# A change to a kernel

A Trainium2 kernel in raw Bass. Each change is traced through the code before it is run; then its result is given, and at the end why.

## The inputs

From the reference program:

~~~python
kernel_name = 'mk_vit_tower_cls_d1_tok_img512_r4_51b2c3'
~~~

The reference program's inputs, by name, type and shape:

~~~text
x: float32 [64, 3, 96, 96]
cls_tok: float32 [1, 1, 128]
L0_tok_w: float32 [128, 768]
L0_tok_b: float32 [128]
L0_attn_Wq: float32 [128, 128]
L0_attn_Wk: float32 [128, 128]
L0_attn_Wv: float32 [128, 128]
L0_attn_Wb: float32 [8, 128]
L0_attn_mixing: float32 [8, 128]
L0_attn_Wd: float32 [128, 128]
L0_attn_bd: float32 [128]
L0_ffn_g1: float32 [128, 8]
L0_ffn_g2: float32 [8, 128, 8]
L0_ffn_W1: float32 [8, 8, 128, 256]
L0_ffn_b1: float32 [8, 8, 256]
L0_ffn_W2: float32 [8, 8, 256, 128]
L0_ffn_b2: float32 [8, 8, 128]
~~~

## The kernel

This version passes the check below. Parts that the changes do not touch are left out, as marked.

~~~python
from contextlib import ExitStack
import concourse.bass as bass
from concourse import mybir
P = 128
IMAGES = 64
PATCHES = 36
TOK = PATCHES + 1
D = 128
K_CHUNKS = 3 * 16 * 16 // P
HEADS = 8
DH = D // HEADS
T = IMAGES * TOK
TILES = -(-T // P)
TP = TILES * P
LAST = T - (TILES - 1) * P
GROUP = 8
GROUPS_OF_IMAGES = IMAGES // GROUP
GP = GROUP * PATCHES
GT = GROUP * TOK
PAIRS = IMAGES // 2
PT = 2 * TOK
HS = HEADS * TOK
NG = 8
NE = 8
EXPERTS = NG * NE
HID = 2 * D
PICKS = 4
EXPERT_TILES = T * PICKS // P + EXPERTS
SLOTS = EXPERT_TILES * P
RING = 6
SPLITS = 3
EPS = 1e-5
SCALE = (D / HEADS) ** -0.5
MID = T // 2
LOW = -3.0e38
C_TOKW = 0
C_Q = C_TOKW + K_CHUNKS * P
C_K = C_Q + D
C_V = C_K + D
C_D = C_V + D
C_R = C_D + D
C_B = C_R + NG + EXPERTS
# ... lines 43 to 47 left out
C_ALL = C_BD + 1
# ... lines 49 to 53 left out
FP16 = mybir.dt.float16
I32 = mybir.dt.int32
ds = bass.ds
def build(nc, patches, small, w1_dram, w2_dram, b2_dram, out):
    assert T * PICKS % P == 0 and EXPERT_TILES % RING == 0 and PAIRS % 2 == 0 and GROUPS_OF_IMAGES % 2 == 0
    with ExitStack() as ctx:
# ... lines 60 to 63 left out
        bank = [ctx.enter_context(nc.psum_tensor(f"bank{i}", [P, 512], F32)) for i in range(8)]
# ... lines 65 to 67 left out
        w1 = sb("w1", [P, EXPERTS * HID])
        w2 = sb("w2", [P, EXPERTS * HID])
        b2 = sb("b2", [EXPERTS, D])
        wp = sb("wp", [P, C_ALL])
# ... lines 72 to 74 left out
        earlier = sb("earlier", [P, P], BF16)
        ones_b = sb("ones_b", [P, P], BF16)
        ones_f = sb("ones_f", [P, EXPERTS])
        eps = sb("eps", [P, 1])
        iota8 = sb("iota8", [P, NE])
        iota_slot = sb("iota_slot", [P, P], FP16)
        iota_tile = sb("iota_tile", [P, EXPERT_TILES], FP16)
        tile_no = sb("tile_no", [P, 2])
        tok_val = sb("tok_val", [P, TILES])
# ... lines 84 to 87 left out
        def at(shape, dt=F32):
            n = 1
            for s in shape[1:]:
                n *= s
            words = n if dt in (F32, I32) else -(-n // 2)
            a = arena[0:shape[0], used[0]:used[0] + words]
            used[0] += words
            assert used[0] <= arena_words, used[0]
            if dt != F32:
                a = a.bitcast(dt)
            if len(shape) > 2:
                names = "abcd"[:len(shape) - 1]
                a = a.rearrange("p (" + " ".join(names) + ") -> p " + " ".join(names),
                                **{k: s for k, s in zip(names, shape[1:])})
            return a
        xnT = at([P, T])
        qT = at([P, TP])
        kT = at([P, T])
        used_ab = used[0]
        x_sb = w2[:, 0:K_CHUNKS * GP * GROUPS_OF_IMAGES].rearrange("p (g c n) -> p g c n", c=K_CHUNKS, n=GP)
        bias_parts = w1[0:HEADS, 0:SPLITS * T // 2].bitcast(BF16).rearrange("p (s t) -> p s t", s=SPLITS)
        squares = at([P, GT])
        spread = at([P, GT])
        inv = at([P, GT])
        cb_f = at([HEADS, GT])
        cb_r = at([HEADS, GT])
        cb_m = at([HEADS, GT])
# ... lines 115 to 117 left out
        km = at([P, 2, 2, HS])
        bias_row = at([SPLITS, 2, HEADS * PT], BF16)
        v_sb = at([P, 2, 2, D])
        e_sb = at([P, 2, HEADS, 64])
        top = at([P, 2, HEADS])
        total = at([P, 2, HEADS])
        inv_total = at([P, 2, HEADS])
# ... lines 125 to 127 left out
        ctxT = sb("ctxT", [P, PT])
# ... lines 129 to 136 left out
        tile_expert = at([1, 2 * P], I32)
# ... lines 138 to 165 left out
        cmp = at([P, EXPERTS])
        e_col = at([P, 2])
        pos_f = at([P, TILES, PICKS])
# ... lines 169 to 176 stand in the diff
        xgT = at([P, 2, P])
        hid = at([P, 2, HID])
        hidT = at([P, 2, 2, P])
        y_sb = at([P, RING, D])
        used[0] = used_c
        pos_now = at([P, 2, PICKS], I32)
        y_got = at([P, 2, PICKS, D])
        c_now = at([P, 2, 2, EXPERTS])
        cT = at([EXPERTS, 2, P])
        acc = at([P, 2, D])
        S = {n: sem(n) for n in """
# ... lines 188 to 194 stand in the diff
            route gap_ready exp_ready mask_ready rank_mm c_ready share_ready step_c ecol_ready erow_mm tiles_known
            onehot_done table_mm table_done rank_read
            idx_copied x_turned xT_done hidden_mm hidden_done hidden_turned relu_done y_mm y_done
            pos_copied c_copied c_turned cT_done b2_mm base_done acc_step acc_done""".split()}
        gathered = [sem(f"gathered{r}") for r in range(RING)]
        y_stored = [sem(f"y_stored{r}") for r in range(RING)]
# ... lines 201 to 205 left out
        def steps(eng, n, lag, step, ahead=0):
            first = (lag + 3) // 2 * 2
            last = n - ahead - (n - ahead - first) % 2
            for i in range(first):
                step(i, i % 2, i, n)
            if last > first:
                with_loop(eng, first, last, 2, lambda i: (step(i, 0, None, n), step(i + 1, 1, None, n)))
            for i in range(last, n + lag):
                step(i, i % 2, i, n)
        def with_loop(eng, a, b, stride, body):
            with eng.Fori(a // stride, b // stride, 1) as n:
                body(n * stride)
        def live(known, lag, n):
# ... lines 219 to 224 stand in the diff
            sp.dma_start(wp[:, :], small).then_inc(S["small_loaded"], 16)
            for g in range(2):
                sp.dma_start(x_sb[:, g], patches[g]).then_inc(x_loaded[g], 16)
            with sp.Fori(1, GROUPS_OF_IMAGES // 2, 1) as turn:
                g = turn * 2
                for r in range(2):
                    sp.wait_ge(x_loaded[r], g * 8)
# ... lines 232 to 252 stand in the diff
            with sp.Fori(0, (TILES - 1) // 2, 1) as turn:
                i = turn * 2
                store_xn(i, 0)
                store_xn(i + 1, 1)
            store_xn(TILES - 1, 0)
# ... lines 258 to 264 stand in the diff
                i = turn * 2
                for r in range(2):
                    sp.wait_ge(S["acc_done"], i + r + 1)
                    sp.dma_start(rows[ds((i + r) * P, P)], acc[:, r]).then_inc(out_stored[r], 16)
            sp.wait_ge(S["acc_done"], TILES)
            sp.dma_start(rows[(TILES - 1) * P:T], acc[0:LAST, 0]).then_inc(out_stored[0], 16)
            sp.wait_ge(out_stored[0], 16 * (TILES // 2 + 1))
            sp.wait_ge(out_stored[1], 16 * (TILES // 2))
        @block.gpsimd
        def _(pool):
# ... lines 275 to 295 left out
            g.iota(tok_val[:, 0:TILES - 1], pattern=[[P, TILES - 1]], base=-MID, channel_multiplier=1,
                   allow_small_or_imprecise_dtypes=True)
# ... lines 298 to 321 stand in the diff
                n_c[0] += 1
                ins.then_inc(S["step_c"], 1)
# ... lines 324 to 342 left out
            def gather(j, r, again):
# ... lines 344 to 346 left out
                g.indirect_dma_start(xg[:, r], None, xn_dram, bass.IndirectOffsetOnAxis(idx_now[:, r:r + 1], 0)
                                     ).then_inc(gathered[r], 16)
# ... lines 349 to 354 left out
            for r in range(RING):
                pool.wait_ge(y_stored[r], 16 * (EXPERT_TILES // RING))
# ... lines 357 to 370 left out
        @block.scalar
        def _(act):
# ... lines 373 to 420 stand in the diff
                             ).then_inc(S["h_rowed"], 1)
            steps(act, TILES, 0, rows_of_h)
            act.wait_ge(S["var_ready"], 1)
            s.activation(sd2, var2, ACT.Sqrt, bias=eps[:, :]).then_inc(S["spread2_done"], 1)
            def rows_of_xn(i, r, known, n):
                act.wait_ge(S["xn_turned"], i + 1)
                if past(known, 2):
                    act.wait_ge(S["logit_mm"], i - 1)
                s.activation(xnT2[:, r], bank[2 + r][:, 0:P], ACT.Copy).then_inc(S["xnT_done"], 1)
            steps(act, TILES, 0, rows_of_xn)
# ... lines 431 to 452 stand in the diff
            def biases(i, r, known, n):
                if live(known, 0, n):
                    if past(known, 2):
# ... lines 456 to 461 left out
                    s.activation(cT[:, r], bank[r][0:EXPERTS, 0:P], ACT.Copy).then_inc(S["cT_done"], 1)
            steps(act, TILES, 0, biases)
        @block.tensor
        def _(pe):
# ... lines 466 to 515 stand in the diff
                        last = t.matmul(scores, ones_b[0:SPLITS, 0:64],
                                        bias_row[:, r].rearrange("s (h a t) -> s h a t", h=HEADS, a=2)[:, :, a],
# ... lines 518 to 548 stand in the diff
                            last = t.matmul(bank[4 + h % 2][64 * a:64 * a + TOK, (h // 2) * DH:(h // 2 + 1) * DH],
# ... lines 550 to 561 stand in the diff
                if past(known, 2):
                    pe.wait_ge(S["h_rowed"], i - 1)
# ... lines 564 to 583 left out
            for k in range(len(rank)):
                n = min(per, regions - k * per)
                t.matmul(rank[k][:, 0:n * EXPERTS], earlier[:, :], seen[:, k * per:k * per + n], start=True, stop=False,
                         skip_group_check=True)
            for j in range(TILES):
                for k in range(len(rank)):
                    a, b = max(j + 1, k * per), min(regions, (k + 1) * per)
                    if a < b:
                        last = t.matmul(rank[k][:, (a - k * per) * EXPERTS:(b - k * per) * EXPERTS], ones_b[:, :],
                                        seen[:, j].unsqueeze(1).to_broadcast([P, b - a, EXPERTS]),
                                        start=False, stop=(j == TILES - 1), skip_group_check=True)
            last.then_inc(S["rank_mm"], 1)
            pe.wait_ge(S["ecol_ready"], 1)
# ... lines 597 to 657 stand in the diff
                if past(known, 2):
                    pe.wait_ge(S["cT_done"], i - 1)
# ... lines 660 to 666 left out
        def _(dve):
            v = nc.vector
            dve.wait_ge(S["small_loaded"], 16)
            dve.wait_ge(S["consts_made"], 1)
            v.tensor_copy(hT[:, 0:T].rearrange("p (b t) -> p b t", t=TOK)[:, :, 0],
# ... lines 672 to 737 stand in the diff
                    last.then_inc(S["xs_copied"], 1)
                    dve.wait_ge(S["exped"], p + 1)
                    v.tensor_reduce(total[:, r], e_sb[:, r, :, 0:TOK], AX.X, ALU.add
                                    ).then_inc(S["summed"], 1)
# ... lines 742 to 762 stand in the diff
                        dve.wait_ge(S["h_turned"], i - 1)
                    v.tensor_copy(hs[:, r], hT[:, ds(i * P, P)]).then_inc(S["hs_copied"], 1)
                if live(known, 1, n):
# ... lines 766 to 775 left out
            v.tensor_scalar(mean2, mean2, 0.5, None, ALU.mult).then_inc(S["var_step"], 1)
# ... lines 777 to 779 left out
            v.tensor_scalar(var2, var2, 1.0 / D, None, ALU.mult).then_inc(S["var_ready"], 1)
# ... lines 781 to 831 left out
            v.tensor_tensor(gap[:, 1], best[:, 1, 1], best[:, 1, 0], ALU.subtract).then_inc(S["gap_ready"], 1)
# ... lines 833 to 847 left out
            for a in range(2):
                for b in range(2):
                    sh2 = share[:, 1, b, :].rearrange("p (i a) -> p i a", a=2)[:, :, a]
                    last = v.tensor_tensor(wk[:, :, a, b], share[:, 0, a, 0:TILES], sh2, ALU.mult)
# ... lines 852 to 869 left out
            for k in range(-(-TILES // per)):
                n = min(per, TILES - k * per)
                last = v.tensor_tensor(prod[:, k * per:k * per + n].rearrange("p i g e -> p i (g e)"),
# ... lines 873 to 892 left out
            link(v.tensor_copy(hi_f, hi_i))
            link(v.scalar_tensor_tensor(out=lo_f, in0=hi_f, scalar=-float(P), in1=pos_f, op0=ALU.mult, op1=ALU.add))
# ... lines 895 to 912 stand in the diff
            dve.wait_ge(S["c_ready"], 1)
            def idx_copy(j, slot):
# ... lines 915 to 934 stand in the diff
            with dve.Fori(2, EXPERT_TILES // RING - 1, 1) as it:
                for slot in range(RING):
                    expert(it * RING + slot, slot % 2, None, EXPERT_TILES, slot, it)
            for j in range(EXPERT_TILES - RING, EXPERT_TILES + 3):
                expert(j, j % 2, j, EXPERT_TILES, j % RING, j // RING)
            for r in range(RING):
                dve.wait_ge(y_stored[r], 16 * (EXPERT_TILES // RING))
            def pos_copy(i, r):
                v.tensor_copy(pos_now[:, r], pos_i[:, ds(i, 1)].rearrange("p i k -> p (i k)")).then_inc(S["pos_copied"], 1)
            pos_copy(0, 0)
            pos_copy(1, 1)
            def combine(i, r, known, n):
# ... lines 947 to 952 left out
                dve.wait_ge(y_fetched[r], (i - r) * 8 * PICKS + 16 * PICKS)
                for k in range(PICKS):
                    ins = v.scalar_tensor_tensor(out=acc[:, r], in0=y_got[:, r, k],
                                                 scalar=weight[:, ds(i, 1), k], in1=acc[:, r], op0=ALU.mult, op1=ALU.add)
                    if k < PICKS - 1:
                        ins.then_inc(S["acc_step"], 1)
                        dve.wait_ge(S["acc_step"], i * (PICKS - 1) + k + 1)
# ... lines 960 to 971 left out
def kernel(x, cls_tok, L0_tok_w, L0_tok_b, L0_attn_Wq, L0_attn_Wk, L0_attn_Wv, L0_attn_Wb, L0_attn_mixing, L0_attn_Wd,
# ... lines 973 to 985 left out
        a(L0_tok_b).reshape(D, 1), a(cls_tok).reshape(D, 1), a(L0_attn_bd).reshape(D, 1)], axis=1)
    w1 = a(L0_ffn_W1).reshape(EXPERTS, D, HID).transpose(1, 0, 2).reshape(D, EXPERTS * HID)
    w2 = a(L0_ffn_W2).reshape(EXPERTS, 2, P, D).transpose(2, 0, 1, 3).reshape(P, EXPERTS * HID)
# ... lines 989 to 997 left out
~~~

## The check

Each version is built for the chip and then run in the instruction-level simulator with its race detector on. The run must end, and the outputs must be finite and agree with the reference within bounds. A version can fail by a data race, a semaphore race, a deadlock, NaN or inf, wrong values, a read of memory that it has not written, or a refusal by the build. The simulator fills memory that was never written with NaN and refuses most reads of bytes that still belong to an earlier tile.

## Change 1, to the kernel above

~~~diff
--- before.py
+++ after.py
@@ -169,8 +169,8 @@
         hi_i = at([P, TILES, PICKS], I32)
         hi_f = at([P, TILES, PICKS])
         lo_f = at([P, TILES, PICKS])
-        onehot_slot = at([P, PICKS, P], FP16)
-        onehot_tile = at([P, PICKS, EXPERT_TILES], FP16)
+        onehot_slot = at([P, 2, PICKS, P], FP16)
+        onehot_tile = at([P, 2, PICKS, EXPERT_TILES], FP16)
         used[0] = used_c
         idx_now = at([P, RING], I32)
         xg = at([P, RING, D])
@@ -188,7 +188,8 @@
             small_loaded b2_loaded w1_loaded w2_loaded bias_stored xn_stored_a xn_stored_b out_stored_a out_stored_b
             x_loaded_a x_loaded_b bias_loaded_a bias_loaded_b
             identity_made consts_made pool_step cls_placed
-            embed_mm h_placed center_mm squared var_mm spread_done inv_done xn_done qk_mm q_done k_done bias_split split_step
+            embed_mm h_placed center_mm squared var_mm spread_done inv_done xn_done qk_mm q_done k_done
+            bias_scaled high_done high_left middle_done middle_left bias_split
             xs_copied qs_copied km_done score_mm v_mm v_done maxed lessened exped summed inverted probs_done
             probs_turned pT_done context_mm ctx_copied context_turned ctxT_done project_mm h_added pads_done
             hs_copied h_turned h_rowed stat_done var_step var_ready spread2_done inv2_done xn_rowed xn_turned xnT_done logit_mm logit_done
@@ -219,6 +220,34 @@
             return known is None or 0 <= known - lag < n
         def past(known, m):
             return known is None or known >= m
+        def ahead_by_lag(eng, lags):
+            for name, lag in lags.items():
+                eng.sem_inc(S[name], lag)
+        def expert_steps(eng, step, lags):
+            deep = max(lags)
+            low = min(lags)
+            def turn_of(turn, known):
+                j0 = turn * RING
+                if known is None or known >= RING:
+                    count = RING + deep - low
+                    _, e = nc.values_load_multi_w_load_instructions(
+                        tile_expert[0:1, ds(j0 - deep, count)], engines=(eng.engine,), min_val=0, max_val=EXPERTS - 1)
+                    first = -deep
+                elif known == 0:
+                    count = RING - low
+                    _, e = nc.values_load_multi_w_load_instructions(
+                        tile_expert[0:1, 0:count], engines=(eng.engine,), min_val=0, max_val=EXPERTS - 1)
+                    first = 0
+                for slot in range(RING):
+                    k = None if known is None else known + slot
+                    if k is not None and k >= EXPERT_TILES + deep:
+                        break
+                    mine = [e[slot - lag - first] if 0 <= slot - lag - first < len(e) else None for lag in lags]
+                    step(j0 + slot, slot % 2, k, EXPERT_TILES, slot, turn, *mine)
+            turn_of(0, 0)
+            with eng.Fori(1, EXPERT_TILES // RING, 1) as it:
+                turn_of(it, None)
+            turn_of(EXPERT_TILES // RING, EXPERT_TILES)
         block = ctx.enter_context(nc.Block())
         @block.sync
         def _(sp):
@@ -232,21 +261,26 @@
                     sp.dma_start(x_sb[:, ds(g + r, 1)], patches[ds(g + r, 1)].rearrange("g p c n -> p g c n")
                                  ).then_inc(x_loaded[r], 16)
             sp.dma_start(b2[:, :], b2_dram).then_inc(S["b2_loaded"], 16)
-            sp.wait_ge(S["bias_split"], GROUPS_OF_IMAGES)
+            sp.wait_ge(S["bias_split"], GROUPS_OF_IMAGES + 2)
             for s in range(SPLITS):
                 sp.dma_start(bias_dram[s], bias_parts[:, s]).then_inc(S["bias_stored"], 16)
             sp.wait_ge(S["bias_stored"], 16 * SPLITS)
+            pieces = PAIRS // 2
+            piece = EXPERTS * HID // pieces
+            def load_weights(k):
+                sp.dma_start(w1[:, ds(k * piece, piece)], w1_dram[:, ds(k * piece, piece)]).then_inc(S["w1_loaded"], 16)
+                sp.dma_start(w2[:, ds(k * piece, piece)], w2_dram[:, ds(k * piece, piece)]).then_inc(S["w2_loaded"], 16)
             for r in range(2):
                 sp.dma_start(bias_row[:, r].rearrange("s (h t) -> s h t", h=HEADS),
                              bias_dram[:, :, r * PT:(r + 1) * PT]).then_inc(bias_loaded[r], 16)
-            sp.dma_start(w1[:, :], w1_dram).then_inc(S["w1_loaded"], 16)
-            sp.dma_start(w2[:, :], w2_dram).then_inc(S["w2_loaded"], 16)
+            load_weights(0)
             with sp.Fori(1, PAIRS // 2, 1) as turn:
                 p = turn * 2
                 for r in range(2):
                     sp.wait_ge(S["score_mm"], p + r - 1)
                     sp.dma_start(bias_row[:, r].rearrange("s (h t) -> s h t", h=HEADS),
                                  bias_dram[:, :, ds((p + r) * PT, PT)]).then_inc(bias_loaded[r], 16)
+                load_weights(turn)
             def store_xn(i, r):
                 sp.wait_ge(S["xn_rowed"], i + 1)
                 sp.dma_start(xn_dram[ds(i * P, P)], xn_row[:, r]).then_inc(xn_stored[r], 16)
@@ -258,7 +292,7 @@
             with sp.Fori(0, EXPERT_TILES // RING, 1) as turn:
                 j = turn * RING
                 for r in range(RING):
-                    sp.wait_ge(S["y_done"], j + r + 1)
+                    sp.wait_ge(S["y_done"], j + r + 1 + 3)
                     sp.dma_start(y_dram[ds((j + r) * P, P)], y_sb[:, r]).then_inc(y_stored[r], 16)
             rows = out.rearrange("b s d -> (b s) d")
             with sp.Fori(0, (TILES - 1) // 2, 1) as turn:
@@ -298,24 +332,25 @@
             g.iota(tok_val[0:LAST, TILES - 1:TILES], pattern=[[P, 1]], base=(TILES - 1) * P - MID, channel_multiplier=1,
                    allow_small_or_imprecise_dtypes=True).then_inc(S["consts_made"], 1)
             mix = wp[:, C_MIX:C_MIX + HEADS].unsqueeze(2).to_broadcast([P, HEADS, TOK])
+            def mix_keys(p, r):
+                for a in range(2):
+                    last = g.tensor_tensor(
+                        km[:, r, a].rearrange("p (h s) -> p h s", h=HEADS),
+                        kT[:, ds(p * PT + a * TOK, TOK)].unsqueeze(1).to_broadcast([P, HEADS, TOK]), mix, ALU.mult)
+                last.then_inc(S["km_done"], 1)
+            pool.wait_ge(S["bias_split"], GROUPS_OF_IMAGES + 2)
+            pool.wait_ge(S["k_done"], GROUPS_OF_IMAGES + 2)
+            mix_keys(0, 0)
             def attend(p, r, known, n):
-                if live(known, 0, n):
-                    if known == 0:
-                        pool.wait_ge(S["k_done"], GROUPS_OF_IMAGES)
-                        pool.wait_ge(S["bias_split"], GROUPS_OF_IMAGES)
-                    if past(known, 2):
-                        pool.wait_ge(S["score_mm"], p - 1)
-                    for a in range(2):
-                        last = g.tensor_tensor(
-                            km[:, r, a].rearrange("p (h s) -> p h s", h=HEADS),
-                            kT[:, ds(p * PT + a * TOK, TOK)].unsqueeze(1).to_broadcast([P, HEADS, TOK]), mix, ALU.mult)
-                    last.then_inc(S["km_done"], 1)
-                if live(known, 1, n):
-                    pool.wait_ge(S["inverted"], p)
-                    e = e_sb[:, 1 - r, :, 0:TOK]
-                    g.tensor_tensor(e, e, inv_total[:, 1 - r].unsqueeze(2).to_broadcast([P, HEADS, TOK]), ALU.mult
-                                    ).then_inc(S["probs_done"], 1)
-            steps(pool, PAIRS, 1, attend)
+                if known is None or known + 1 < n:
+                    if past(known, 1):
+                        pool.wait_ge(S["score_mm"], p)
+                    mix_keys(p + 1, 1 - r)
+                pool.wait_ge(S["inverted"], p + 1)
+                e = e_sb[:, r, :, 0:TOK]
+                g.tensor_tensor(e, e, inv_total[:, r].unsqueeze(2).to_broadcast([P, HEADS, TOK]), ALU.mult
+                                ).then_inc(S["probs_done"], 1)
+            steps(pool, PAIRS, 0, attend, ahead=1)
             pool.wait_ge(S["share_ready"], 1)
             n_c = [0]
             def link(ins):
@@ -373,48 +408,44 @@
             s = nc.scalar
             act.wait_ge(S["small_loaded"], 16)
             act.wait_ge(S["consts_made"], 1)
+            ahead_by_lag(act, {"spread_done": 1, "q_done": 2})
             def embed(i, r, known, n):
                 if live(known, 0, n):
                     act.wait_ge(S["embed_mm"], i + 1)
                     s.activation(hT[:, ds(i * GT, GT)].rearrange("p (b t) -> p b t", t=TOK)[:, :, 1:TOK],
                                  bank[0][:, 0:GP].rearrange("p (b t) -> p b t", t=PATCHES), ACT.Identity,
                                  bias=wp[:, C_TOKB:C_TOKB + 1]).then_inc(S["h_placed"], 1)
-                if live(known, 1, n):
-                    act.wait_ge(S["var_mm"], i)
-                    if past(known, 2):
-                        act.wait_ge(S["inv_done"], i - 1)
-                    s.activation(spread, bank[3][:, 0:GT], ACT.Sqrt, bias=eps[:, :]).then_inc(S["spread_done"], 1)
                 if live(known, 2, n):
-                    act.wait_ge(S["qk_mm"], i - 1)
+                    act.wait_ge(S["qk_mm"], i + 1)
                     s.activation(qT[:, ds((i - 2) * GT, GT)], bank[4][:, 0:GT], ACT.Copy, scale=SCALE
                                  ).then_inc(S["q_done"], 1)
+                if live(known, 1, n):
+                    act.wait_ge(S["var_mm"], i + 1)
+                    s.activation(spread, bank[3][:, 0:GT], ACT.Sqrt, bias=eps[:, :]).then_inc(S["spread_done"], 1)
                 if live(known, 0, n):
                     act.wait_ge(S["center_mm"], i + 1)
                     s.activation(squares, bank[1 + r][:, 0:GT], ACT.Square).then_inc(S["squared"], 1)
             steps(act, GROUPS_OF_IMAGES, 2, embed)
+            ahead_by_lag(act, {"v_done": 1, "pT_done": 1, "ctxT_done": 3})
             def attend(p, r, known, n):
-                if live(known, 0, n):
-                    act.wait_ge(S["lessened"], p + 1)
-                    s.activation(e_sb[:, r, :, 0:TOK], e_sb[:, r, :, 0:TOK], ACT.Exp).then_inc(S["exped"], 1)
+                if live(known, 3, n):
+                    act.wait_ge(S["context_turned"], p + 1)
+                    s.activation(ctxT[:, :].rearrange("p (a t) -> p a t", a=2),
+                                 bank[6][:, 0:P].rearrange("p (a t) -> p a t", a=2)[:, :, 0:TOK], ACT.Copy
+                                 ).then_inc(S["ctxT_done"], 1)
                 if live(known, 1, n):
-                    act.wait_ge(S["v_mm"], p)
-                    if past(known, 3):
-                        act.wait_ge(S["context_mm"], p - 2)
+                    act.wait_ge(S["v_mm"], p + 1)
                     s.activation(v_sb[:, 1 - r], bank[2][:, 0:2 * D].rearrange("p (a d) -> p a d", a=2), ACT.Copy
                                  ).then_inc(S["v_done"], 1)
-                    act.wait_ge(S["probs_turned"], p)
+                    act.wait_ge(S["probs_turned"], p + 1)
                     s.activation(pT[:, 1 - r],
                                  bank[3][:, :].rearrange("p (h a t) -> p h a t", h=4, a=2)[:, :, :, 0:TOK],
                                  ACT.Copy).then_inc(S["pT_done"], 1)
-                if live(known, 3, n):
-                    act.wait_ge(S["context_turned"], p - 2)
-                    if past(known, 4):
-                        act.wait_ge(S["project_mm"], p - 3)
-                    s.activation(ctxT[:, :].rearrange("p (a t) -> p a t", a=2),
-                                 bank[6][:, 0:P].rearrange("p (a t) -> p a t", a=2)[:, :, 0:TOK], ACT.Copy
-                                 ).then_inc(S["ctxT_done"], 1)
+                if live(known, 0, n):
+                    act.wait_ge(S["lessened"], p + 1)
+                    s.activation(e_sb[:, r, :, 0:TOK], e_sb[:, r, :, 0:TOK], ACT.Exp).then_inc(S["exped"], 1)
             steps(act, PAIRS, 3, attend)
-            act.wait_ge(S["h_added"], PAIRS)
+            act.wait_ge(S["h_added"], PAIRS + 3)
             def rows_of_h(i, r, known, n):
                 act.wait_ge(S["h_turned"], i + 1)
                 s.activation(h_tok[:, ds(i, 1)].rearrange("p i d -> p (i d)"), bank[r][:, 0:P], ACT.Copy
@@ -431,22 +462,18 @@
             act.wait_ge(S["gap_ready"], 1)
             s.activation(egap, gap, ACT.Exp).then_inc(S["exp_ready"], 1)
             act.wait_ge(S["tiles_known"], 1)
-            def expert(j, r, known, n):
+            ahead_by_lag(act, {"relu_done": 2})
+            def expert(j, r, known, n, slot, turn, e):
                 if live(known, 0, n):
                     act.wait_ge(S["x_turned"], j + 1)
-                    if past(known, 2):
-                        act.wait_ge(S["hidden_mm"], j - 1)
                     s.activation(xgT[:, r], bank[r][:, 0:P], ACT.Copy).then_inc(S["xT_done"], 1)
                 if live(known, 2, n):
-                    e = act.value_load(tile_expert[0:1, ds(j - 2, 1)], min_val=0, max_val=EXPERTS - 1)
-                    act.wait_ge(S["hidden_turned"], j - 1)
-                    if past(known, 4):
-                        act.wait_ge(S["y_mm"], j - 3)
+                    act.wait_ge(S["hidden_turned"], j + 1)
                     for half in range(2):
                         last = s.activation(hidT[:, r, half], bank[4 + r][:, half * P:half * P + P], ACT.Relu,
                                             bias=wp[:, ds(C_B1 + 2 * e + half, 1)])
                     last.then_inc(S["relu_done"], 1)
-            steps(act, EXPERT_TILES, 2, expert)
+            expert_steps(act, expert, [2])
             act.wait_ge(S["c_ready"], 1)
             for r in range(RING):
                 act.wait_ge(y_stored[r], 16 * (EXPERT_TILES // RING))
@@ -466,50 +493,39 @@
             t = nc.tensor
             pe.wait_ge(S["small_loaded"], 16)
             pe.wait_ge(S["consts_made"], 1)
+            ahead_by_lag(pe, {"var_mm": 1, "qk_mm": 2})
+            pe.wait_ge(S["cls_placed"], 1)
             def embed(i, r, known, n):
                 if live(known, 0, n):
                     pe.wait_ge(x_loaded[r], (i - r) * 8 + 16)
-                    if past(known, 1):
-                        pe.wait_ge(S["h_placed"], i)
                     for c in range(K_CHUNKS):
                         last = t.matmul(bank[0][:, 0:GP], wp[:, C_TOKW + c * P:C_TOKW + (c + 1) * P],
                                         x_sb[:, ds(i, 1), c].rearrange("p g n -> p (g n)"),
                                         start=(c == 0), stop=(c == K_CHUNKS - 1))
                     last.then_inc(S["embed_mm"], 1)
+                if live(known, 2, n):
+                    pe.wait_ge(S["xn_done"], i)
+                    xn = xnT[:, ds((i - 2) * GT, GT)]
+                    t.matmul(bank[4][:, 0:GT], wp[:, C_Q:C_Q + D], xn, start=True, stop=True)
+                    t.matmul(bank[5][:, 0:GT], wp[:, C_K:C_K + D], xn, start=True, stop=True)
+                    t.matmul(bank[6][0:HEADS, 0:GT], wp[:, C_B:C_B + HEADS], xn, start=True, stop=True
+                             ).then_inc(S["qk_mm"], 1)
                 if live(known, 1, n):
                     pe.wait_ge(S["squared"], i)
-                    if past(known, 2):
-                        pe.wait_ge(S["spread_done"], i - 1)
                     t.matmul(bank[3][:, 0:GT], average[:, :], squares, start=True, stop=True).then_inc(S["var_mm"], 1)
-                if live(known, 2, n):
-                    pe.wait_ge(S["xn_done"], i - 1)
-                    if past(known, 3):
-                        pe.wait_ge(S["q_done"], i - 2)
-                        pe.wait_ge(S["k_done"], i - 2)
-                        pe.wait_ge(S["bias_split"], i - 2)
-                    xg_ = xnT[:, ds((i - 2) * GT, GT)]
-                    t.matmul(bank[4][:, 0:GT], wp[:, C_Q:C_Q + D], xg_, start=True, stop=True)
-                    t.matmul(bank[5][:, 0:GT], wp[:, C_K:C_K + D], xg_, start=True, stop=True)
-                    t.matmul(bank[6][0:HEADS, 0:GT], wp[:, C_B:C_B + HEADS], xg_, start=True, stop=True
-                             ).then_inc(S["qk_mm"], 1)
                 if live(known, 0, n):
                     pe.wait_ge(S["h_placed"], i + 1)
-                    if past(known, 2):
-                        pe.wait_ge(S["xn_done"], i - 1)
-                    else:
-                        pe.wait_ge(S["cls_placed"], 1)
                     t.matmul(bank[1 + r][:, 0:GT], center[:, :], hT[:, ds(i * GT, GT)], start=True, stop=True
                              ).then_inc(S["center_mm"], 1)
             steps(pe, GROUPS_OF_IMAGES, 2, embed)
-            pe.wait_ge(S["q_done"], GROUPS_OF_IMAGES)
-            pe.wait_ge(S["k_done"], GROUPS_OF_IMAGES)
+            pe.wait_ge(S["q_done"], GROUPS_OF_IMAGES + 2)
+            pe.wait_ge(S["k_done"], GROUPS_OF_IMAGES + 2)
+            ahead_by_lag(pe, {"v_mm": 1, "probs_turned": 1, "context_mm": 2, "context_turned": 3, "project_mm": 3})
             def attend(p, r, known, n):
                 if live(known, 0, n):
                     pe.wait_ge(S["qs_copied"], p + 1)
                     pe.wait_ge(S["km_done"], p + 1)
                     pe.wait_ge(bias_loaded[r], (p - r) * 8 + 16)
-                    if past(known, 2):
-                        pe.wait_ge(S["lessened"], p - 1)
                     for a in range(2):
                         scores = bank[r][64 * a:64 * a + 64, 0:HS]
                         t.matmul(scores, qs[:, r, a], km[:, r, a], start=True, stop=False)
@@ -518,31 +534,26 @@
                                         start=False, stop=True)
                     last.then_inc(S["score_mm"], 1)
                 if live(known, 3, n):
-                    pe.wait_ge(S["ctx_copied"], p - 2)
-                    if past(known, 4):
-                        pe.wait_ge(S["ctxT_done"], p - 3)
+                    pe.wait_ge(S["ctx_copied"], p)
                     t.transpose(bank[6][:, 0:P], ctx_sb[:, :], ident[:, :]).then_inc(S["context_turned"], 1)
+                if live(known, 2, n):
+                    pe.wait_ge(S["pT_done"], p)
                 if live(known, 1, n):
                     pe.wait_ge(S["xs_copied"], p)
-                    if past(known, 2):
-                        pe.wait_ge(S["v_done"], p - 1)
                     for a in range(2):
                         last = t.matmul(bank[2][:, a * D:(a + 1) * D], xs[:, 1 - r, a],
                                         wp[:, C_V:C_V + D], start=True, stop=True)
                     last.then_inc(S["v_mm"], 1)
                     pe.wait_ge(S["probs_done"], p)
-                    if past(known, 2):
-                        pe.wait_ge(S["pT_done"], p - 1)
-                    if past(known, 3):
-                        pe.wait_ge(S["ctx_copied"], p - 2)
                     for h in range(0, HEADS, 2):
                         last = t.transpose(bank[3][:, h * 64:h * 64 + P],
                                            e_sb[:, 1 - r, h:h + 2].rearrange("p h s -> p (h s)"), ident[:, :])
                     last.then_inc(S["probs_turned"], 1)
+                if live(known, 3, n):
+                    pe.wait_ge(S["ctxT_done"], p + 1)
+                    t.matmul(bank[7][:, 0:PT], wp[:, C_D:C_D + D], ctxT[:, :], start=True, stop=True
+                             ).then_inc(S["project_mm"], 1)
                 if live(known, 2, n):
-                    if known is not None and known > n:
-                        pe.wait_ge(S["pT_done"], p - 1)
-                        pe.wait_ge(S["ctx_copied"], p - 2)
                     for a in range(2):
                         for h in range(HEADS):
                             o = 64 * (h % 2)
@@ -550,12 +561,6 @@
                                             pT[o:o + TOK, r, h // 2, a],
                                             v_sb[o:o + TOK, r, a, h * DH:(h + 1) * DH], start=True, stop=True)
                     last.then_inc(S["context_mm"], 1)
-                if live(known, 3, n):
-                    pe.wait_ge(S["ctxT_done"], p - 2)
-                    if past(known, 4):
-                        pe.wait_ge(S["h_added"], p - 3)
-                    t.matmul(bank[7][:, 0:PT], wp[:, C_D:C_D + D], ctxT[:, :], start=True, stop=True
-                             ).then_inc(S["project_mm"], 1)
             steps(pe, PAIRS, 3, attend)
             def rows_of_h(i, r, known, n):
                 pe.wait_ge(S["hs_copied"], i + 1)
@@ -597,61 +602,42 @@
             for c in range(2):
                 last = t.matmul(bank[3][0:1, c * P:(c + 1) * P], e_col[:, c:c + 1], ident[:, :], start=True, stop=True)
             last.then_inc(S["erow_mm"], 1)
-            def table(i, first, final, known):
+            def table(i, r, known, n):
+                pe.wait_ge(S["onehot_done"], i + 1)
                 for k in range(PICKS):
-                    pe.wait_ge(S["onehot_done"], i * PICKS + k + 1)
-                    t.matmul(bank[4][:, 0:EXPERT_TILES], onehot_slot[:, k], onehot_tile[:, k],
-                             start=(first and k == 0), stop=(final and k == PICKS - 1), skip_group_check=True
-                             ).then_inc(S["table_mm"], 1)
-            table(0, True, False, 0)
-            with pe.Fori(1, TILES - 1, 1) as i:
-                table(i, False, False, None)
-            table(TILES - 1, False, True, TILES - 1)
-            pe.wait_ge(S["w1_loaded"], 16)
-            pe.wait_ge(S["w2_loaded"], 16)
+                    last = t.matmul(bank[4][:, 0:EXPERT_TILES], onehot_slot[:, r, k], onehot_tile[:, r, k],
+                                    start=(known == 0 and k == 0), stop=(known == n - 1 and k == PICKS - 1),
+                                    skip_group_check=True)
+                last.then_inc(S["table_mm"], 1)
+            steps(pe, TILES, 0, table)
+            pe.wait_ge(S["w1_loaded"], 16 * (PAIRS // 2))
+            pe.wait_ge(S["w2_loaded"], 16 * (PAIRS // 2))
             pe.wait_ge(S["tiles_known"], 1)
             pe.wait_ge(S["table_done"], 1)
-            def expert(j, r, known, n, slot):
-                if live(known, 0, n):
-                    pe.wait_ge(gathered[slot], (j - slot) * 16 // RING + 16 if known is not None else ring_value(j, slot))
-                    if past(known, 2):
-                        pe.wait_ge(S["xT_done"], j - 1)
+            ahead_by_lag(pe, {"hidden_mm": 1, "hidden_turned": 2, "y_mm": 3})
+            def expert(j, r, known, n, slot, turn, e1, e3):
+                if live(known, 0, n):
+                    pe.wait_ge(gathered[slot], turn * 16 + 16)
                     t.transpose(bank[r][:, 0:P], xg[:, slot], ident[:, :]).then_inc(S["x_turned"], 1)
                 if live(known, 1, n):
-                    e = pe.value_load(tile_expert[0:1, ds(j - 1, 1)], min_val=0, max_val=EXPERTS - 1)
                     pe.wait_ge(S["xT_done"], j)
-                    if past(known, 3):
-                        pe.wait_ge(S["hidden_done"], j - 2)
-                    t.matmul(bank[3 - r][:, 0:HID], xgT[:, 1 - r], w1[:, ds(e * HID, HID)], start=True, stop=True
+                    t.matmul(bank[3 - r][:, 0:HID], xgT[:, 1 - r], w1[:, ds(e1 * HID, HID)], start=True, stop=True
                              ).then_inc(S["hidden_mm"], 1)
                 if live(known, 2, n):
-                    pe.wait_ge(S["hidden_done"], j - 1)
-                    if past(known, 4):
-                        pe.wait_ge(S["relu_done"], j - 3)
+                    pe.wait_ge(S["hidden_done"], j)
                     for half in range(2):
                         last = t.transpose(bank[4 + r][:, half * P:half * P + P], hid[:, r, half * P:half * P + P],
                                            ident[:, :])
                     last.then_inc(S["hidden_turned"], 1)
                 if live(known, 3, n):
-                    e = pe.value_load(tile_expert[0:1, ds(j - 3, 1)], min_val=0, max_val=EXPERTS - 1)
-                    pe.wait_ge(S["relu_done"], j - 2)
-                    if past(known, 5):
-                        pe.wait_ge(S["y_done"], j - 4)
+                    if not live(known, 2, n):
+                        pe.wait_ge(S["y_done"], j - 1)
+                    pe.wait_ge(S["relu_done"], j)
                     for half in range(2):
                         last = t.matmul(bank[7 - r][:, 0:D], hidT[:, 1 - r, half],
-                                        w2[:, ds(e * HID + half * D, D)], start=(half == 0), stop=(half == 1))
+                                        w2[:, ds(e3 * HID + half * D, D)], start=(half == 0), stop=(half == 1))
                     last.then_inc(S["y_mm"], 1)
-            def ring_value(j, slot):
-                return round_of[0] * 16 + 16
-            round_of = [None]
-            for j in range(RING):
-                expert(j, j % 2, j, EXPERT_TILES, j % RING)
-            with pe.Fori(1, EXPERT_TILES // RING, 1) as it:
-                round_of[0] = it
-                for slot in range(RING):
-                    expert(it * RING + slot, slot % 2, None, EXPERT_TILES, slot)
-            for j in range(EXPERT_TILES, EXPERT_TILES + 3):
-                expert(j, j % 2, j, EXPERT_TILES, j % RING)
+            expert_steps(pe, expert, [1, 3])
             pe.wait_ge(S["b2_loaded"], 16)
             def biases(i, r, known, n):
                 pe.wait_ge(S["c_copied"], i + 1)
@@ -672,66 +658,57 @@
                           wp[:, C_CLS:C_CLS + 1].to_broadcast([P, IMAGES])).then_inc(S["cls_placed"], 1)
             v.memset(hT[:, T:TP], 0.0)
             v.memset(qT[:, T:TP], 0.0).then_inc(S["pads_done"], 1)
+            ahead_by_lag(dve, {"inv_done": 1, "xn_done": 1, "k_done": 2, "bias_scaled": 2, "high_done": 2,
+                               "high_left": 2, "middle_done": 2, "middle_left": 2, "bias_split": 2})
             def embed(i, r, known, n):
+                if live(known, 2, n):
+                    dve.wait_ge(S["qk_mm"], i + 1)
+                    v.tensor_copy(kT[:, ds((i - 2) * GT, GT)], bank[5][:, 0:GT]).then_inc(S["k_done"], 1)
+                    def part(n_):
+                        return bias_parts[:, n_, ds((i - 2) * GT, GT)]
+                    v.tensor_scalar(cb_f, bank[6][0:HEADS, 0:GT], SCALE, None, ALU.mult).then_inc(S["bias_scaled"], 1)
+                    dve.wait_ge(S["bias_scaled"], i + 1)
+                    v.tensor_copy(part(0), cb_f).then_inc(S["high_done"], 1)
+                    dve.wait_ge(S["high_done"], i + 1)
+                    v.tensor_tensor(cb_r, cb_f, part(0), ALU.subtract).then_inc(S["high_left"], 1)
+                    dve.wait_ge(S["high_left"], i + 1)
+                    v.tensor_copy(part(1), cb_r).then_inc(S["middle_done"], 1)
+                    dve.wait_ge(S["middle_done"], i + 1)
+                    v.tensor_tensor(cb_m, cb_r, part(1), ALU.subtract).then_inc(S["middle_left"], 1)
+                    dve.wait_ge(S["middle_left"], i + 1)
+                    v.tensor_copy(part(2), cb_m).then_inc(S["bias_split"], 1)
                 if live(known, 1, n):
-                    dve.wait_ge(S["spread_done"], i)
-                    if past(known, 2):
-                        dve.wait_ge(S["xn_done"], i - 1)
+                    dve.wait_ge(S["spread_done"], i + 1)
                     v.reciprocal(inv, spread).then_inc(S["inv_done"], 1)
-                    dve.wait_ge(S["inv_done"], i)
-                    dve.wait_ge(S["center_mm"], i)
+                    dve.wait_ge(S["inv_done"], i + 1)
                     v.tensor_tensor(xnT[:, ds((i - 1) * GT, GT)], bank[2 - r][:, 0:GT], inv, ALU.mult
                                     ).then_inc(S["xn_done"], 1)
-                if live(known, 2, n):
-                    dve.wait_ge(S["qk_mm"], i - 1)
-                    v.tensor_copy(kT[:, ds((i - 2) * GT, GT)], bank[5][:, 0:GT]).then_inc(S["k_done"], 1)
-                    done = (i - 2) * 5
-                    if past(known, 3):
-                        dve.wait_ge(S["bias_split"], i - 2)
-                    def part(n_):
-                        return bias_parts[:, n_, ds((i - 2) * GT, GT)]
-                    v.tensor_scalar(cb_f, bank[6][0:HEADS, 0:GT], SCALE, None, ALU.mult).then_inc(S["split_step"], 1)
-                    dve.wait_ge(S["split_step"], done + 1)
-                    v.tensor_copy(part(0), cb_f).then_inc(S["split_step"], 1)
-                    dve.wait_ge(S["split_step"], done + 2)
-                    v.tensor_tensor(cb_r, cb_f, part(0), ALU.subtract).then_inc(S["split_step"], 1)
-                    dve.wait_ge(S["split_step"], done + 3)
-                    v.tensor_copy(part(1), cb_r).then_inc(S["split_step"], 1)
-                    dve.wait_ge(S["split_step"], done + 4)
-                    v.tensor_tensor(cb_m, cb_r, part(1), ALU.subtract).then_inc(S["split_step"], 1)
-                    dve.wait_ge(S["split_step"], done + 5)
-                    v.tensor_copy(part(2), cb_m).then_inc(S["bias_split"], 1)
             steps(dve, GROUPS_OF_IMAGES, 2, embed)
-            dve.wait_ge(S["q_done"], GROUPS_OF_IMAGES)
+            dve.wait_ge(S["q_done"], GROUPS_OF_IMAGES + 2)
             dve.wait_ge(S["pads_done"], 1)
-            def copies(p, r, again):
-                if again:
-                    dve.wait_ge(S["score_mm"], p - 1)
+            def copies(p, r):
                 for a in range(2):
                     last = v.tensor_copy(qs[:, r, a], qT[:, ds(p * PT + a * TOK, 64)])
                 last.then_inc(S["qs_copied"], 1)
             dve.wait_ge(S["squared"], GROUPS_OF_IMAGES)
-            dve.wait_ge(S["var_mm"], GROUPS_OF_IMAGES)
-            dve.wait_ge(S["bias_split"], GROUPS_OF_IMAGES)
+            dve.wait_ge(S["var_mm"], GROUPS_OF_IMAGES + 1)
+            dve.wait_ge(S["bias_split"], GROUPS_OF_IMAGES + 2)
             v.memset(xs.rearrange("p r a t -> p (r a t)"), 0.0)
             v.memset(e_sb.rearrange("p r h s -> p (r h s)"), 0.0).then_inc(S["pads_done"], 1)
             dve.wait_ge(S["pads_done"], 2)
-            copies(0, 0, False)
+            copies(0, 0)
+            ahead_by_lag(dve, {"h_added": 3, "ctx_copied": 2})
             def attend(p, r, known, n):
                 if live(known, 0, n):
                     if known is None or known + 1 < n:
-                        copies(p + 1, 1 - r, known is None or known >= 1)
+                        copies(p + 1, 1 - r)
                     dve.wait_ge(S["score_mm"], p + 1)
                     sc = bank[r][:, 0:HS].rearrange("p (h s) -> p h s", h=HEADS)
                     e = e_sb[:, r, :, 0:TOK]
                     v.tensor_reduce(top[:, r], sc, AX.X, ALU.max).then_inc(S["maxed"], 1)
                     dve.wait_ge(S["maxed"], p + 1)
-                    if past(known, 2):
-                        dve.wait_ge(S["probs_turned"], p - 1)
                     v.tensor_tensor(e, sc, top[:, r].unsqueeze(2).to_broadcast([P, HEADS, TOK]), ALU.subtract
                                     ).then_inc(S["lessened"], 1)
-                    if past(known, 2):
-                        dve.wait_ge(S["v_mm"], p - 1)
                     for a in range(2):
                         last = v.tensor_copy(xs[:, r, a].rearrange("p (o t) -> p o t", o=2)[:, :, 0:TOK],
                                              xnT[:, ds(p * PT + a * TOK, TOK)].unsqueeze(1).to_broadcast([P, 2, TOK]))
@@ -742,21 +719,19 @@
                     dve.wait_ge(S["summed"], p + 1)
                     v.reciprocal(inv_total[:, r], total[:, r]).then_inc(S["inverted"], 1)
                 if live(known, 3, n):
-                    dve.wait_ge(S["project_mm"], p - 2)
+                    dve.wait_ge(S["project_mm"], p + 1)
                     hp = hT[:, ds((p - 3) * PT, PT)]
                     v.scalar_tensor_tensor(out=hp, in0=bank[7][:, 0:PT], scalar=wp[:, C_BD:C_BD + 1], in1=hp,
                                            op0=ALU.add, op1=ALU.add).then_inc(S["h_added"], 1)
                 if live(known, 2, n):
-                    dve.wait_ge(S["context_mm"], p - 1)
-                    if past(known, 3):
-                        dve.wait_ge(S["context_turned"], p - 2)
+                    dve.wait_ge(S["context_mm"], p + 1)
                     for o in range(2):
                         last = v.tensor_copy(
                             ctx_sb[:, :].rearrange("p (h o d) -> p h o d", o=2, d=DH)[:, :, o],
                             bank[4 + o][:, 0:D // 2].rearrange("p (h d) -> p h d", d=DH))
                     last.then_inc(S["ctx_copied"], 1)
             steps(dve, PAIRS, 3, attend, ahead=1)
-            dve.wait_ge(S["h_added"], PAIRS)
+            dve.wait_ge(S["h_added"], PAIRS + 3)
             def rows_of_h(i, r, known, n):
                 if live(known, 0, n):
                     if past(known, 2):
@@ -895,18 +870,16 @@
             dve.wait_ge(S["erow_mm"], 1)
             v.tensor_scalar(tile_expert, bank[3][0:1, 0:2 * P], float(EXPERTS - 1), None, ALU.min
                             ).then_inc(S["tiles_known"], 1)
-            def one_hots(i, again):
+            def one_hots(i, r, known, n):
+                if past(known, 2):
+                    dve.wait_ge(S["table_mm"], i - 1)
                 for k in range(PICKS):
-                    if again:
-                        dve.wait_ge(S["table_mm"], (i - 1) * PICKS + k + 1)
-                    v.tensor_scalar(onehot_slot[:, k], iota_slot[:, :],
-                                    lo_f[:, ds(i, 1), k], None, ALU.is_equal)
-                    v.tensor_scalar(onehot_tile[:, k], iota_tile[:, :], hi_f[:, ds(i, 1), k],
-                                    tok_val[:, ds(i, 1)], ALU.is_equal, ALU.mult).then_inc(S["onehot_done"], 1)
-            one_hots(0, False)
-            with dve.Fori(1, TILES, 1) as i:
-                one_hots(i, True)
-            dve.wait_ge(S["table_mm"], TILES * PICKS)
+                    v.tensor_scalar(onehot_slot[:, r, k], iota_slot[:, :], lo_f[:, ds(i, 1), k], None, ALU.is_equal)
+                    last = v.tensor_scalar(onehot_tile[:, r, k], iota_tile[:, :], hi_f[:, ds(i, 1), k],
+                                           tok_val[:, ds(i, 1)], ALU.is_equal, ALU.mult)
+                last.then_inc(S["onehot_done"], 1)
+            steps(dve, TILES, 0, one_hots)
+            dve.wait_ge(S["table_mm"], TILES)
             v.tensor_scalar(slot_token, bank[4][:, 0:EXPERT_TILES], float(MID), None, ALU.add
                             ).then_inc(S["table_done"], 1)
             dve.wait_ge(S["table_done"], 1)
@@ -915,20 +888,19 @@
                 v.tensor_copy(idx_now[:, slot:slot + 1], slot_token[:, ds(j, 1)]).then_inc(S["idx_copied"], 1)
             for j in range(RING):
                 idx_copy(j, j)
+            ahead_by_lag(dve, {"hidden_done": 1, "y_done": 3})
             def expert(j, r, known, n, slot, it):
                 if live(known, 1, n):
-                    dve.wait_ge(S["hidden_mm"], j)
-                    if past(known, 3):
-                        dve.wait_ge(S["hidden_turned"], j - 2)
+                    dve.wait_ge(S["hidden_mm"], j + 1)
                     v.tensor_copy(hid[:, 1 - r], bank[3 - r][:, 0:HID]).then_inc(S["hidden_done"], 1)
                     if known is None or known - 1 + RING < n:
                         back = (slot - 1) % RING
                         idx_copy(j - 1 + RING, back)
                 if live(known, 3, n):
-                    dve.wait_ge(S["y_mm"], j - 2)
                     back = (slot - 3) % RING
                     if past(known, RING + 3):
                         dve.wait_ge(y_stored[back], 16 * (it if slot >= 3 else it - 1))
+                    dve.wait_ge(S["y_mm"], j + 1)
                     v.tensor_copy(y_sb[:, back], bank[7 - r][:, 0:D]).then_inc(S["y_done"], 1)
             for j in range(2 * RING):
                 expert(j, j % 2, j, EXPERT_TILES, j % RING, j // RING)
~~~

### Trace

1. Hunks, in order.
   - `onehot_slot`/`onehot_tile` get two slots.
   - `split_step` becomes five semaphores.
   - New helpers are `ahead_by_lag` (`sem_inc` by the lag) and `expert_steps` (batched expert loads).
   - SP: `bias_split` threshold +2, weights loaded in 16 pieces, `y_done` +3.
   - Pool: `mix_keys` one pair ahead.
   - ACT, PE, DVE: embed, attend and expert reordered, many WAR waits removed, thresholds shifted.
   - PE and DVE: the table loop runs by `steps`, with one increment per tile.

2. Semaphore arithmetic. Each pre-incremented name is counted only by the engine that pre-increments it.
   - At i=1 DVE waits `spread_done` 2 = 1 + spread(0).
   - At i=2 PE waits `xn_done` 2 = 1 + xn(0).
   - At p=3 PE waits `ctx_copied` 3 = 2 + ctx(0), and `ctxT_done` 4 = 3 + 1.
   - At j=3 PE waits `relu_done` 3 = 2 + relu(0), and SP's first `y_done` threshold is 4 = 3 + 1.
   - Could a wait be met by the pre-increment alone? Every threshold exceeds the lag, so real work is always needed.
   - Final thresholds: `bias_split`, `q_done`, `k_done` 8+2; `var_mm` 8+1; `h_added` 32+3. All agree.

3. Embed, PE order: embed(i), qk(i-2), var(i-1), center(i).
   - bank 0: the removed `h_placed` i wait was already made before center(i-1).
   - banks 4-6, overwritten by qk(i-2): `pe.wait_ge(S["xn_done"], i)` means xn(i-2) has ended. It sits in DVE step i-1 after the kT copy and split of i-3. It needed spread(i-2), which ACT issues after q(i-3). The Trainium skill states that the ScalarE and VectorE queues are strict FIFO, and the `bias_scaled` wait also closes the bank 6 read. At i=9, xn(7) follows k(6) and q(6) likewise.
   - bank 3: var(i-1) follows that same wait, which implies spread(i-2).
   - banks 1/2: center(i) overwrites what xn(i-2) read, again behind `xn_done` i. `cls_placed` is now waited before the loop.

4. Embed single buffers.
   - `squares`: Square(i) follows ACT's wait on `var_mm` i+1, which is var(i-1).
   - `spread`: is reciprocal(i-2) finished? ACT first waits `qk_mm` i+1, and qk(i-2) needed xn(i-2). For i=1 there is no predecessor. At i=8 q(6) is live before spread(7).
   - `inv` and `cb_m`: DVE waits `qk_mm` i+1, which descends from xn(i-2), issued after the previous split. In-step RAWs each have their own wait, with value i+1, which for the split is 2 + (i-1).
   - xn's dropped `center_mm` wait is implied by spread, var, squared and center.

5. Attend, progress. PE step p needs qs(p), km(p), ctx(p-3), pT(p-2), xs(p-1), probs(p-1) from steps p-1, and ctxT(p-3) from the front of ACT step p, whose transpose is issued earlier in the same PE step. ACT's exp(p) needs DVE's lessened(p), which needs only score(p). Does Pool hold anything up? `mix_keys(p + 1, 1 - r)` waits score(p-1), already issued. No cycle appears. Pool's static steps are 0, 1, 30, 31, and 31 skips the extra mix, giving 32 in all.

6. Attend WAR, with removed waits.
   - bank[r], score(p) against lessened(p-2): qs(p) is copied at the start of DVE step p-1, behind lessened(p-2).
   - `qs[1-r]`: DVE step p-1 waited score(p-1).
   - `e_sb`, `xs`, `inv_total`: DVE waits score(p), issued after PE step p-1, which held probs_turned(p-2), v(p-2) and the wait on probs(p-2). The skill says MATMULs start and complete in program order.
   - banks 2 and 3: `pe.wait_ge(S["pT_done"], p)` is pT(p-2), and ACT copied v(p-2) before it.
   - `v_sb`, `pT`: ACT waits v(p-1), behind context(p-3) on PE.
   - banks 4/5: context(p-2) follows `ctx_copied` p, which is ctx(p-3); at p=33 that branch is still live.
   - bank 6: the project of step p-1 waited ctxT(p-4).
   - `ctxT`: context_turned(p-3) follows project(p-4).
   - `ctx_sb`: context(p-2) follows transpose(p-3) on PE.
   - bank 7: ctx(p-3) is issued in DVE step p-1 after h_added(p-4), so the PE wait covers it; at p=34 it covers h_added(30).

7. Early Pool write. `mix_keys(0, 0)` may cover embed scratch; the reset lines are left out. Its `bias_split` 10 wait follows the last reads of `cb_m`, `inv`, `spread` and `squares`, and `k_done` 10 covers kT.

8. Weights. piece = 16384/16 = 1024, with turns 0 to 15, so each semaphore reaches 256 = `16 * (PAIRS // 2)`. The first piece follows `bias_stored` and the full `bias_split`, so `bias_parts` in w1 and `x_sb` in w2 are dead. Only the full total is waited on, so DMA completion order is harmless.

9. Table, 19 tiles. `steps` gives static 0, 1, a loop over 2..17, and static 18. `start` is true only for known 0, k 0; `stop` only for tile 18. DVE at i=2 waits `table_mm` 1 = table(0), freeing slot 0; the end waits 19. The second slots add 256 + 276 words, 2128 bytes. The arena size is left out, so that total cannot be formed. Later buffers from `used_c` are written after `table_done`.

10. Expert loads.
   - PE lags [1,3]: turn 0 loads 5; e1 is index slot-1, e3 is slot-3. Looped turns load 8 from j0-3, with e1 at slot+2 ≤ 7 and e3 at slot.
   - ACT: 4 in turn 0, then 6 at index slot.
   - Last turn j0=138: PE reads entries 135..142 and ACT 136..141. `tile_expert` holds 256, all written by the min with 63. Could a None be used? Only before that stage is live.
   - Both engines wait `tiles_known` first. Whether the loading call accepts these arguments is a builder matter not printed.

11. Expert WAR.
   - bank[r]: PE step j-1 waited xT(j-2).
   - bank[3-r]: step j-1 waited hid(j-3).
   - bank[4+r]: step j-1 waited relu(j-4).
   - bank[7-r], y(j-3) against the copy of y(j-5): hid(j-2) is in DVE step j-1, behind it. At j=140 that wait is gone; is it replaced? `pe.wait_ge(S["y_done"], j - 1)` = 139 = 3 + 136, exactly copy(135).
   - `xgT`, `hid`, `hidT`: each writer waits a PE result of step j, later than the old reader in step j-1.
   - `y_sb` still waits `y_stored`, now before `y_mm`; that store depends on an older copy only, so no cycle forms.

12. Weighing. No fault was found in the printed lines. The riskiest access is the last y matmul into bank 7-r, closed by the `y_done` j-1 wait at j=140; next is bank 4 in embed, closed by `xn_done` i through ACT's new order. Residual doubt is the unseen arena size and the builder's new calls. The forecast is a pass.

Verdict before the run: it passes the check (chance of passing: 84 in 100).

### Result

The version passed the check.

## Why change 1 passed

A near version failed with a data race:

~~~text
PsumBankConflict: PSUM bank conflict (core 0): PE WRITE(bank7) and the earlier DVE READ(bank7) both use PSUM bank 7, partitions 0-31, and nothing orders them: the earlier instruction is DVE instruction #1148 and engine PE is only synchronized with DVE instructions through #1147.
Prior Instruction I-3680 : DVE TensorCopy wait:S[y_mm]>=139 out=[dt.float32@arena_set+8064:[[14400, 128], [1, 128]]] in=[dt.float32@bank7_set:[[512, 128], [1, 128]]]  update:S[y_done]++1
[cut]
~~~

From that version to this one:

~~~diff
--- before.py
+++ after.py
@@ -227,5 +227,6 @@
             deep = max(lags)
             low = min(lags)
-            def turn_of(j0, known):
+            def turn_of(turn, known):
+                j0 = turn * RING
                 if known is None or known >= RING:
                     count = RING + deep - low
@@ -243,9 +244,9 @@
                         break
                     mine = [e[slot - lag - first] if 0 <= slot - lag - first < len(e) else None for lag in lags]
-                    step(j0 + slot, slot % 2, k, EXPERT_TILES, *mine)
+                    step(j0 + slot, slot % 2, k, EXPERT_TILES, slot, turn, *mine)
             turn_of(0, 0)
             with eng.Fori(1, EXPERT_TILES // RING, 1) as it:
-                turn_of(it * RING, None)
-            turn_of(EXPERT_TILES, EXPERT_TILES)
+                turn_of(it, None)
+            turn_of(EXPERT_TILES // RING, EXPERT_TILES)
         block = ctx.enter_context(nc.Block())
         @block.sync
@@ -463,5 +464,5 @@
             act.wait_ge(S["tiles_known"], 1)
             ahead_by_lag(act, {"relu_done": 2})
-            def expert(j, r, known, n, e):
+            def expert(j, r, known, n, slot, turn, e):
                 if live(known, 0, n):
                     act.wait_ge(S["x_turned"], j + 1)
@@ -615,10 +616,7 @@
             pe.wait_ge(S["table_done"], 1)
             ahead_by_lag(pe, {"hidden_mm": 1, "hidden_turned": 2, "y_mm": 3})
-            expert_slot = [0]
-            def expert(j, r, known, n, e1, e3):
-                slot = expert_slot[0] % RING
-                expert_slot[0] += 1
-                if live(known, 0, n):
-                    pe.wait_ge(gathered[slot], 16 if known is not None else (j - slot) // RING * 16 + 16)
+            def expert(j, r, known, n, slot, turn, e1, e3):
+                if live(known, 0, n):
+                    pe.wait_ge(gathered[slot], turn * 16 + 16)
                     t.transpose(bank[r][:, 0:P], xg[:, slot], ident[:, :]).then_inc(S["x_turned"], 1)
                 if live(known, 1, n):
@@ -633,4 +631,6 @@
                     last.then_inc(S["hidden_turned"], 1)
                 if live(known, 3, n):
+                    if not live(known, 2, n):
+                        pe.wait_ge(S["y_done"], j - 1)
                     pe.wait_ge(S["relu_done"], j)
                     for half in range(2):
~~~

The easiest place to break is the drain of the expert pipeline. PE writes y(j-3) into `bank[7 - r]` two steps after y(j-5) used that bank, and the change removes the direct `y_done` wait. While stage 2 is live, `pe.wait_ge(S["hidden_done"], j)` replaces it: it means hid(j-2), which DVE issues after copy(j-5). With EXPERT_TILES = 138, stage 2 is dead at j = 140. There `pe.wait_ge(S["y_done"], j - 1)` asks for 139 = 3 + 136, so copy(135) has ended before y(137) enters bank 7.

The near version lacks that guarded wait. Its message names a DVE TensorCopy with `S[y_mm]>=139`, which is copy(135) at j = 138, against a PE write of bank 7, likely the y(137) matmul. "Only synchronized with DVE instructions through #1147" fits PE's last wait on a DVE semaphore, at j = 139, `hidden_done` 139 = 1 + 138, likely hid(137), just ahead of #1148. The other differing lines only pass `slot` and `turn` and restate the `gathered` threshold.

The deciding rule is the skill's: two engines on one PSUM bank and quadrant must be ordered by a semaphore. The message applies it. Strict FIFO on ScalarE and VectorE and the program order of MATMULs on PE, also from the skill, together with the waits that remain, carry the other removed waits.

The trace in hindsight. The forecast was right. Step 11 decided it: it asked whether the lost wait at j=140 was replaced and found `y_done` 139, exactly the near version's fault. The recount agrees: 138 expert tiles, 19 token tiles, `w1_loaded` 256, 2128 extra bytes, entries 135..142 in PE's last turn, and bank 7 at p=34 covered by ctx(31) behind h_added(30). Steps 7, 9 and 10 left open the arena reset, the arena size and the builder's load call; the pass settles that these get through the build and the simulator. A chip run is not run.

To carry over. When a pipelined loop drops a direct buffer-free wait because an earlier stage's wait implies it, check the drain steps where that earlier stage is no longer live and confirm that another wait still orders the reuse of the bank.
